# A change to a kernel

A Trainium2 kernel in Tile. Each change is traced through the code before it is run; then its result is given, and at the end why.

## The inputs

From the reference program:

~~~python
kernel_name = 'mk_flamingo_gated_d2_seqx_r4_57d6a2'
~~~

The reference program's inputs, by name, type and shape:

~~~text
x: float32 [8, 512, 512]
ctx_2048: float32 [8, 64, 512]
mask_BxS2_bk0: bool [8, 64]
g_xattn: float32 [2]
g_ffn: float32 [2]
L0_xattn_Wq: float32 [512, 512]
L0_xattn_Wg: float32 [512, 512]
L0_xattn_bg: float32 [512]
L0_xattn_Wkv: float32 [1024, 512]
L0_xattn_Wo: float32 [512, 512]
L0_ffn_proj1: float32 [2048, 512]
L0_ffn_proj1_bias: float32 [2048]
L0_ffn_proj2: float32 [512, 2048]
L0_ffn_proj2_bias: float32 [512]
L0_ffn_gate_w: float32 [512, 8]
L1_ffn_gate_weight: float32 [32, 512]
L1_ffn_gate_up_proj: float32 [32, 384, 512]
L1_ffn_down_proj: float32 [32, 512, 192]
L1_ffn_merge_groups: int32 [32]
L1_ffn_dominant_experts: int32 [8]
~~~

## The kernel

This version passes the check below.

~~~python
import math
from contextlib import ExitStack
import concourse.bass as bass
import concourse.tile as tile
from concourse import mybir
from concourse._compat import with_exitstack
from concourse.bass import ds, ts
from concourse.masks import make_identity
F32 = mybir.dt.float32
I32 = mybir.dt.int32
U8 = mybir.dt.uint8
BF16 = mybir.dt.bfloat16
AF = mybir.ActivationFunctionType
ALU = mybir.AluOpType
AX = mybir.AxisListType
PSUM = bass.MemoryType.PSUM
P = 128
B, S, D = 8, 512, 512
M = 64
NT = S // P
NC = D // P
HD = 32
DFF = 2048
NF = DFF // P
E, G, I = 32, 8, 192
NJ = G * I // P
LN_EPS = 1e-5
ATT_EPS = 1e-6
NEG = 1e30
H2 = 256
@with_exitstack
def flamingo_kernel(
    ctx: ExitStack,
    tc: tile.TileContext,
    x: bass.AP,
    ctx_in: bass.AP,
    mask: bass.AP,
    g_xattn: bass.AP,
    g_ffn: bass.AP,
    wq: bass.AP,
    wg: bass.AP,
    bg: bass.AP,
    wkv: bass.AP,
    wo: bass.AP,
    p1: bass.AP,
    b1: bass.AP,
    p2: bass.AP,
    b2: bass.AP,
    router: bass.AP,
    gu: bass.AP,
    dn: bass.AP,
    mg: bass.AP,
    de: bass.AP,
    out: bass.AP,
):
    nc = tc.nc
    stack = ctx.enter_context
    const = stack(tc.tile_pool(name="const", bufs=1))
    work = stack(tc.tile_pool(name="work", bufs=2))
    small = stack(tc.tile_pool(name="small", bufs=2))
    dram = stack(tc.tile_pool(name="dram", bufs=1, space=bass.MemoryType.DRAM))
    phase = ExitStack()
    awork = phase.enter_context(tc.tile_pool(name="attention", bufs=1))
    first = ExitStack()
    start = first.enter_context(tc.tile_pool(name="start", bufs=1))
    ps = phase.enter_context(tc.tile_pool(name="ps", bufs=4, space=PSUM))
    kvp = first.enter_context(tc.tile_pool(name="kvp", bufs=2, space=PSUM))
    bank = {"ps": ps}
    def psum(name):
        return bank["ps"].tile([P, 512], F32, tag="ps", name=name)
    def acc_bank(name):
        return bank["acc"].tile([P, 2, H2], F32, tag="acc", name=name)
    def temp(name):
        return work.tile([P, 512], F32, tag="t2", name=name, bufs=8)
    def halves(t):
        return t.rearrange("p (n t) -> p n t", t=H2)
    RING = 16
    def ring(name):
        return work.tile([P, 2, H2], F32, tag="ring", name=name, bufs=RING)
    xs = {}
    between = {
        (ph, b): dram.tile([P, NT, D], F32, tag=f"x_{ph}_{b}", name=f"x_{ph}_{b}")
        for ph in ("ff0", "ff1")
        for b in range(B)
    }
    def load_x(ph, b):
        t = work.tile([P, NT, D], F32, tag="x", name=f"x_{ph}{b}", bufs=3)
        if ph == "xa0":
            src = x[ts(b, S), :].rearrange("(t p) d -> p t d", p=P)
        else:
            src = between[ph, b]
        nc.sync.dma_start(out=t, in_=src)
        xs[ph, b] = t
    stores = []
    def flush():
        while stores:
            store_x(*stores.pop(0))
    def store_x(ph, b):
        t = xs.pop((ph, b))
        if ph == "ff1":
            for i in range(NT):
                nc.sync.dma_start(out=out[ds(b * S + i * P, P), :], in_=t[:, i, :])
        else:
            nc.sync.dma_start(out=between[{"xa0": "ff0", "ff0": "ff1"}[ph], b], in_=t)
    ctx_pairs = [start.tile([P, D], F32, tag=f"ctx{n}", name=f"ctx2_{n}") for n in range(B // 2)]
    w_kv = {}
    def load_ctx(pair):
        nc.sync.dma_start(out=ctx_pairs[pair], in_=ctx_in[ts(pair, P), :])
    def load_kv(what, at):
        for c in range(NC):
            t = ring(f"w_{what}{c}").rearrange("p n f -> p (n f)")
            nc.sync.dma_start(out=t, in_=wkv[ts(c, P), at : at + D])
            w_kv[what, c] = t
    load_ctx(0)
    load_kv("k", 0)
    load_x("xa0", 0)
    load_ctx(1)
    load_kv("v", D)
    load_ctx(2)
    load_ctx(3)
    ident = const.tile([P, P], F32, tag="ident", name="ident")
    make_identity(nc, ident)
    heads = awork.tile([P, HD], F32, tag="heads", name="heads")
    nc.vector.memset(heads, 0.0)
    for h in range(P // HD):
        nc.vector.memset(heads[ts(h, HD), ts(h, 8)], 1.0)
    neg_half = const.tile([P, NT], F32, tag="neg_half", name="neg_half")
    nc.vector.memset(neg_half, -0.5)
    bg_sb = const.tile([P, NC], F32, tag="bg", name="bg_sb")
    for c in range(NC):
        nc.gpsimd.dma_start(out=bg_sb[ts(c, HD), :], in_=bg.rearrange("(h e) c -> c e h", e=HD)[c])
    bg_half = const.tile([P, NC], F32, tag="bgh", name="bg_half")
    nc.vector.tensor_scalar(bg_half, bg_sb, 0.5, None, ALU.mult)
    gates_in = const.tile([P, 4], F32, tag="gates_in", name="gates_in")
    nc.gpsimd.dma_start(out=gates_in[:, 0:2], in_=g_xattn.partition_broadcast(P))
    nc.gpsimd.dma_start(out=gates_in[:, 2:4], in_=g_ffn.partition_broadcast(P))
    gates = const.tile([P, 4], F32, tag="gates", name="gates")
    nc.scalar.activation(gates, gates_in, AF.Tanh)
    gates_half = const.tile([P, 4], F32, tag="gates_half", name="gates_half")
    nc.vector.tensor_scalar(gates_half, gates, 0.5, None, ALU.mult)
    gate_xa0, gate_xa1, gate_ff0 = gates_half[:, 0:1], gates[:, 1:2], gates[:, 2:3]
    gate_ff1 = gates_half[:, 3:4]
    def combining(eng, w, gate):
        sub = ALU.subtract
        if gate is not None:
            for t in w[0:4]:
                eng.tensor_scalar(t, t, gate, None, ALU.mult)
                yield
        eng.tensor_tensor(w[5], w[3], w[1], sub)
        yield
        eng.tensor_tensor(w[1], w[1], w[0], sub)
        yield
        eng.tensor_tensor(w[4], w[3], w[1], sub)
        yield
        eng.tensor_tensor(w[6], w[2], w[4], sub)
        yield
    def combine(eng, w, gate):
        for _ in combining(eng, w, gate):
            pass
    def open_attention(name):
        t = awork.tile([P, 7, 2, H2], F32, tag=name, name=name)
        return [t[:, k] for k in range(7)]
    w_q, w_g, w_o = (open_attention(n) for n in ("w_q", "w_g", "w_o"))
    for half in range(2):
        for j in range(2):
            rows = wq.rearrange("(c p) f -> p c f", p=P)
            nc.sync.dma_start(out=w_q[2 * half + j], in_=rows[:, ts(half, 2), ts(j, H2)])
    raw_g = []
    for c in range(NC):
        raw_g.append(ring(f"raw_g{c}").rearrange("p n f -> p (n f)"))
        nc.sync.dma_start(out=raw_g[c], in_=wg[ts(c, P), :])
    rows = wo.rearrange("(c h e) f -> c h e f", c=NC, h=NC)
    for j in range(2):
        for h in range(NC):
            for c in range(NC):
                nc.sync.dma_start(
                    out=w_o[2 * (h // 2) + j][ts(c, HD), h % 2, :], in_=rows[c, h][:, ts(j, H2)]
                )
    load_x("xa0", 1)
    def order_gate():
        for c in range(NC):
            t = raw_g[c].rearrange("p (c h e) -> p h c e", c=NC, h=NC)
            for j in range(2):
                dst = w_g[2 * (c // 2) + j][:, c % 2, :].rearrange("p (h c e) -> p h c e", h=2, c=NC)
                nc.scalar.copy(dst, t[:, ts(j, 2)])
        combine(nc.gpsimd, w_g, None)
        combine(nc.gpsimd, w_o, gate_xa0)
    store = {
        (ph, kind, i, q): dram.tile([P, 2, H2], F32, tag=f"{ph}_{kind}{i}_{q}", name=f"{ph}_{kind}{i}_{q}")
        for ph, kind, n in (("ff0", "up", 4), ("ff0", "down", 4), ("ff1", "up", 6), ("ff1", "down", 3))
        for i in range(n)
        for q in range(7)
    }
    picked = []
    def pick_experts():
        for g in range(G):
            picked.append(nc.sync.value_load(de_sb[0:1, g : g + 1], min_val=0, max_val=E - 1))
    def pieces(lo, hi, cut):
        at = lo
        while at < hi:
            end = min(hi, (at // I + 1) * I, (at // cut + 1) * cut)
            yield at // I, at, end
            at = end
    def raw_p1(t, i):
        src = p1.rearrange("(c p) f -> p c f", p=P)
        for half in range(2):
            for j in range(2):
                nc.sync.dma_start(
                    out=t[2 * half + j],
                    in_=src[:, ts(half, 2), DFF // 2 * j + H2 * i : DFF // 2 * j + H2 * (i + 1)],
                )
    def raw_p2(t, i):
        src = p2.rearrange("(c p) f -> p c f", p=P)
        for half in range(2):
            for j in range(2):
                c = NF // 2 * half + 2 * i
                nc.sync.dma_start(out=t[2 * half + j], in_=src[:, c : c + 2, ts(j, H2)])
    def raw_gu(t, i):
        for g, lo, hi in pieces(H2 * i, H2 * (i + 1), H2):
            for j in range(2):
                at = j * I + lo - g * I
                for half in range(2):
                    nc.sync.dma_start(
                        out=t[2 * half + j][:, :, lo - H2 * i : hi - H2 * i],
                        in_=gu[ds(picked[g], 1), ts(half, H2), at : at + hi - lo].rearrange(
                            "o (c p) f -> p (o c) f", p=P
                        ),
                    )
    def raw_dn(t, i):
        for g, lo, hi in pieces(512 * i, 512 * (i + 1), P):
            c = lo // P - 4 * i
            for j in range(2):
                nc.sync.dma_start(
                    out=t[2 * (c // 2) + j][lo % P : (hi - 1) % P + 1, c % 2, :],
                    in_=dn[ds(picked[g], 1), lo - g * I : hi - g * I, ts(j, H2)].rearrange(
                        "o i h -> (o i) h"
                    ),
                )
    def build_weights(ph, tile7):
        todo = {
            "ff0": (("up", raw_p1, 4, None), ("down", raw_p2, 4, gate_ff0)),
            "ff1": (("up", raw_gu, 6, None), ("down", raw_dn, 3, gate_ff1)),
        }[ph]
        todo = [(kind, raw, i, gate) for kind, raw, n, gate in todo for i in range(n)]
        def load(kind, raw, i, gate):
            t = tile7(f"{ph}_{kind}{i}")
            raw(t, i)
            return t
        t = load(*todo[0])
        yield
        for n, (kind, raw, i, gate) in enumerate(todo):
            following = load(*todo[n + 1]) if n + 1 < len(todo) else None
            yield from combining(nc.gpsimd, t, gate)
            for q in range(7):
                nc.sync.dma_start(out=store[ph, kind, i, q], in_=t[q])
            yield
            t = following
    def normed(ph, b, tag):
        xb = xs[ph, b]
        xnT = work.tile([P, NC, S], F32, tag="xnT", name=f"xnT_{tag}")
        mv = small.tile([P, NT, 2], F32, tag="mv", name=f"mv_{tag}")
        for t in range(NT):
            st = small.tile([P, 6], F32, tag="st", name=f"st_{tag}_{t}")
            nc.vector.bn_stats(st, xb[:, t, :])
            nc.vector.bn_aggr(mv[:, t, :], st)
        var = small.tile([P, NT], F32, tag="var", name=f"var_{tag}")
        nc.vector.tensor_scalar(var, mv[:, :, 1], LN_EPS, None, ALU.add)
        rstd = small.tile([P, NT], F32, tag="rstd", name=f"rstd_{tag}")
        nc.gpsimd.tensor_tensor(rstd, var, neg_half, ALU.pow)
        if ph == "xa0":
            yield
        for t in range(NT):
            xn = work.tile([P, D], F32, tag="xn", name=f"xn_{tag}_{t}")
            nc.vector.tensor_scalar(
                xn, xb[:, t, :], mv[:, t, 0:1], rstd[:, t : t + 1], ALU.subtract, ALU.mult
            )
            pt = psum(f"pt_{tag}_{t}").rearrange("p (c q) -> p c q", q=P)
            for c in range(NC):
                nc.tensor.transpose(pt[:, c, :], xn[:, ts(c, P)], ident)
            nc.scalar.copy(xnT[:, :, ts(t, P)], pt)
            yield
        return xnT
    blocks = {}
    kv = {}
    def keys_values():
        ctxT, k, v = {}, {}, {}
        def transposed(pair):
            pt = psum(f"pctx_{pair}").rearrange("p (c q) -> p c q", q=P)
            for c in range(NC):
                nc.tensor.transpose(pt[:, c, :], ctx_pairs[pair][:, ts(c, P)], ident)
            ctxT[pair] = start.tile([P, NC, P], F32, tag="ctxT", name=f"ctxT_{pair}", bufs=2)
            nc.scalar.copy(ctxT[pair], pt)
        def projected(pair):
            pk, pv = psum(f"pk_{pair}"), psum(f"pv_{pair}")
            for p, what in ((pk, "k"), (pv, "v")):
                for c in range(NC):
                    nc.tensor.matmul(
                        p, lhsT=ctxT[pair][:, c, :], rhs=w_kv[what, c], start=c == 0, stop=c == NC - 1
                    )
            k[pair] = start.tile([P, D], F32, tag="k", name=f"k_{pair}", bufs=2)
            features(k[pair], pk, f"k_{pair}")
            v[pair] = start.tile([P, NC, P + HD], F32, tag="v", name=f"v_{pair}", bufs=2)
            nc.gpsimd.memset(v[pair][:, :, P : P + HD], 1.0)
            nc.scalar.copy(v[pair][:, :, 0:P], pv.rearrange("p (c q) -> p c q", q=P))
        def summed(pair):
            p = [kvp.tile([P, NC, H2], F32, tag="kv", name=f"pkv_{2 * pair + r}") for r in range(2)]
            for c in range(NC):
                for r in range(2):
                    rows = ts(r, M)
                    nc.tensor.matmul(
                        p[r][:, c, 0 : P + HD],
                        lhsT=k[pair][rows, ts(c, P)],
                        rhs=v[pair][rows, c, :],
                        start=True,
                        stop=True,
                    )
            for r in range(2):
                b = 2 * pair + r
                summary = awork.tile([P, NC, HD], F32, tag=f"summary{b}", name=f"summary_{b}")
                for h in range(NC):
                    nc.scalar.copy(summary[ts(h, HD)], p[r][ts(h, HD), :, ts(h, HD)])
                ksum = awork.tile([P, NC, HD], F32, tag=f"ksum{b}", name=f"ksum_{b}")
                nc.vector.tensor_tensor(
                    ksum, p[r][:, :, P : P + HD], heads.unsqueeze(1).to_broadcast([P, NC, HD]), ALU.mult
                )
                kv[b] = summary, ksum
        transposed(0)
        yield
        for pair in range(B // 2):
            if pair + 1 < B // 2:
                transposed(pair + 1)
            projected(pair)
            yield
            if pair:
                summed(pair - 1)
            yield
        summed(B // 2 - 1)
        yield
    def features(dst, src, tag):
        shape = [P, *src.shape[1:]]
        e = temp(f"fe_{tag}")
        if len(shape) == 3:
            e = halves(e)
        nc.scalar.activation(e, src, AF.Relu, scale=-1.0)
        nc.scalar.activation(e, e, AF.Exp, scale=-1.0)
        nc.vector.scalar_tensor_tensor(dst, src, 0.0, e, ALU.max, ALU.add)
    def prep_xa0(b):
        xnT = yield from normed("xa0", b, f"xa0_{b}")
        yield "last"
        blocks["xa0", b] = xnT, token_combinations("xa0", b, xnT)
    def token_combinations(ph, b, xnT):
        s = work.tile([P, 4, 2, H2], F32, tag="S", name=f"S_{ph}_{b}", bufs=1)
        a11, a12 = xnT[:, 0:2, 0:H2], xnT[:, 2:4, 0:H2]
        a21, a22 = xnT[:, 0:2, H2:S], xnT[:, 2:4, H2:S]
        nc.vector.tensor_tensor(s[:, 0], a21, a22, ALU.add)
        nc.vector.tensor_tensor(s[:, 1], s[:, 0], a11, ALU.subtract)
        nc.vector.tensor_tensor(s[:, 2], a11, a21, ALU.subtract)
        nc.vector.tensor_tensor(s[:, 3], a12, s[:, 1], ALU.subtract)
        return s
    def prep_ff0(b):
        yield
        xnT = yield from normed("ff0", b, f"ff0_{b}")
        xb = xs["ff0", b]
        for t in range(NT):
            nc.gpsimd.tensor_tensor(xb[:, t, :], xb[:, t, :], b2_sb, ALU.add)
        yield "last"
        blocks["ff0", b] = xnT, token_combinations("ff0", b, xnT)
    def cross_attention(b):
        xb = xs["ff1", b]
        c2 = hpool.tile([P, D], F32, tag="ctx", name=f"ctxd_{b}", bufs=2)
        for h in range(2):
            nc.gpsimd.dma_start(out=c2[ts(h, M), :], in_=ctx_in[ts(b, M), :])
        maskf = small.tile([P, M], F32, tag="maskf", name=f"maskf_{b}")
        nc.vector.tensor_copy(maskf, mask_sb[:, ts(b, M)])
        shift = small.tile([P, M], F32, tag="shift", name=f"shift_{b}")
        nc.vector.tensor_scalar(shift, maskf, 1.0, NEG, ALU.subtract, ALU.mult)
        gate = small.tile([P, 1], F32, tag="gate", name=f"gate_{b}")
        nc.vector.reduce_max(gate, maskf, AX.X)
        nc.vector.tensor_scalar(gate, gate, gate_xa1, None, ALU.mult)
        pt = psum(f"pctxd_{b}").rearrange("p (c q) -> p c q", q=P)
        for c in range(NC):
            nc.tensor.transpose(pt[:, c, 0:M], c2[0:M, ts(c, P)], ident[0:M, 0:M])
        ctxT = hpool.tile([P, NC, M], F32, tag="ctxdT", name=f"ctxdT_{b}", bufs=1)
        nc.scalar.copy(ctxT, pt[:, :, 0:M])
        xnT = yield from normed("ff1", b, f"xa1_{b}")
        psc = psum(f"psc_{b}")[:, 0 : NT * M].rearrange("p (t m) -> p t m", m=M)
        for t in range(NT):
            for c in range(NC):
                nc.tensor.matmul(
                    psc[:, t, :],
                    lhsT=xnT[:, c, ts(t, P)],
                    rhs=ctxT[:, c, :],
                    start=c == 0,
                    stop=c == NC - 1,
                )
        sc = hpool.tile([P, NT, M], F32, tag="sc", name=f"sc_{b}", bufs=1)
        nc.vector.scalar_tensor_tensor(
            sc, psc, 1.0 / math.sqrt(D), maskf.unsqueeze(1).to_broadcast([P, NT, M]), ALU.mult, ALU.mult
        )
        nc.vector.tensor_tensor(sc, sc, shift.unsqueeze(1).to_broadcast([P, NT, M]), ALU.add)
        top = small.tile([P, NT], F32, tag="top", name=f"top_{b}")
        nc.vector.tensor_reduce(top, sc, AX.X, ALU.max, negate=True)
        yield
        total = small.tile([P, NT], F32, tag="total", name=f"total_{b}")
        for t in range(NT):
            nc.scalar.activation(
                sc[:, t, :], sc[:, t, :], AF.Exp, bias=top[:, t : t + 1], accum_out=total[:, t : t + 1]
            )
        coef = small.tile([P, NT], F32, tag="coef", name=f"coef_{b}")
        nc.vector.reciprocal(coef, total)
        nc.vector.tensor_scalar(coef, coef, gate, None, ALU.mult)
        yield
        pe = psum(f"pe_{b}")[:, 0 : 2 * P].rearrange("p (u q) -> p u q", q=P)
        for u in range(NT // 2):
            nc.tensor.transpose(
                pe[:, u, :], sc[:, ts(u, 2), :].rearrange("p t m -> p (t m)"), ident
            )
        eT = hpool.tile([P, NT // 2, P], F32, tag="eT", name=f"eT_{b}", bufs=1)
        nc.scalar.copy(eT, pe)
        yield
        for t in range(NT):
            pr = psum(f"pr_{b}_{t}")
            half = ts(t % 2, M)
            nc.tensor.matmul(pr, lhsT=eT[half, t // 2, :], rhs=c2[half, :], start=True, stop=True)
            nc.vector.scalar_tensor_tensor(
                xb[:, t, :], pr, coef[:, t : t + 1], xb[:, t, :], ALU.mult, ALU.add
            )
            if t % 2:
                yield
    def prep_ff1(b):
        yield
        yield from cross_attention(b)
        xnT = yield from normed("ff1", b, f"ff1_{b}")
        pl = psum(f"pl_{b}")[:, 0 : NT * E].rearrange("p (t e) -> p t e", e=E)
        for t in range(NT):
            for c in range(NC):
                nc.tensor.matmul(
                    pl[:, t, :],
                    lhsT=xnT[:, c, ts(t, P)],
                    rhs=router_sb[:, c, :],
                    start=c == 0,
                    stop=c == NC - 1,
                )
        top = small.tile([P, NT], F32, tag="rtop", name=f"rtop_{b}")
        nc.vector.tensor_reduce(top, pl, AX.X, ALU.max, negate=True)
        pr = work.tile([P, NT, E], F32, tag="router", name=f"router_{b}", bufs=1)
        for t in range(NT):
            nc.scalar.activation(pr[:, t, :], pl[:, t, :], AF.Exp, bias=top[:, t : t + 1])
        yield
        best = small.tile([P, NT, 8], F32, tag="best", name=f"best_{b}")
        rest = work.tile([P, NT, E], F32, tag="rest", name=f"rest_{b}", bufs=1)
        for t in range(NT):
            nc.vector.max(best[:, t, :], pr[:, t, :])
            nc.vector.match_replace(rest[:, t, :], best[:, t, :], pr[:, t, :], 0.0)
        total = small.tile([P, NT], F32, tag="rtotal", name=f"rtotal_{b}")
        nc.vector.tensor_reduce(total, best, AX.X, ALU.add)
        nc.vector.reciprocal(total, total)
        nc.vector.tensor_tensor(pr, pr, rest, ALU.subtract)
        nc.vector.tensor_tensor(pr, pr, total.unsqueeze(2).to_broadcast([P, NT, E]), ALU.mult)
        yield
        parts = work.tile([P, NT, 3, E], BF16, tag="parts", name=f"parts_{b}", bufs=1)
        for k in range(3):
            nc.vector.tensor_copy(parts[:, :, k, :], pr)
            if k < 2:
                nc.vector.tensor_tensor(pr, pr, parts[:, :, k, :], ALU.subtract)
        pw = bank["ps"].tile([P, 1024], BF16, tag="ps", name=f"pw_{b}")
        for t in range(NT):
            nc.tensor.transpose(
                pw[0 : 3 * E, ts(t, P)], parts[:, t].rearrange("p k e -> p (k e)"), ident_bf
            )
        weights = work.tile([3 * E, S], BF16, tag="weights", name=f"weights_{b}", bufs=2)
        nc.scalar.copy(weights, pw[0 : 3 * E, 0:S])
        yield "last"
        blocks["ff1", b] = xnT, token_combinations("ff1", b, xnT), weights
    ident_bf = const.tile([P, P], BF16, tag="ident_bf", name="ident_bf")
    nc.vector.tensor_copy(ident_bf, ident)
    ORDER = (1, 2, 6, 5, 7, 4, 3)
    SLOT = {1: 0, 2: 2, 3: 3, 4: 6, 5: 1, 6: 4, 7: 5}
    BANK = {1: "x", 6: "x", 7: "x", 4: "x", 5: "w", 3: "w", 2: "z"}
    OPENS = (1, 5, 2)
    class Unit:
        banks: dict
        def step(self, m):
            name = BANK[m]
            if m in OPENS:
                self.banks[name] = acc_bank(f"{name}_{self.tag}")
            self.product(m, self.banks[name])
            self.after(m, self.banks[name])
        def weights(self, m):
            return ring_w.pop((self.ph, self.kind, self.b, self.i, m))
        def mark(self, m, k):
            return dict(start=m in OPENS and k == 0, stop=True, skip_group_check=True)
    class Up(Unit):
        kind = "up"
        def __init__(self, ph, b, i):
            self.ph, self.b, self.i, self.tag = ph, b, i, f"{ph}_{b}_{i}"
            self.banks, self.s = {}, {}
        def product(self, m, p):
            xnT, s = blocks[self.ph, self.b][0:2]
            (w,) = self.weights(m)
            for n in range(2):
                for c in range(2):
                    moving = {
                        1: xnT[:, c, 0:H2],
                        2: xnT[:, 2 + c, 0:H2],
                        4: xnT[:, 2 + c, H2:S],
                        5: s[:, 0, c, :],
                        6: s[:, 1, c, :],
                        7: s[:, 2, c, :],
                        3: s[:, 3, c, :],
                    }[m]
                    nc.tensor.matmul(
                        p[:, n, :],
                        lhsT=w[:, c, ts(n, P)],
                        rhs=moving,
                        **self.mark(m, 2 * n + c),
                    )
        def after(self, m, p):
            if m in (1, 6, 7):
                self.s[m] = halves(temp(f"u{m}_{self.tag}"))
                nc.scalar.copy(self.s[m], p)
            if m == 2:
                self.part(1, 1, p, self.s[1])
            if m == 7:
                self.part(2, 2, self.banks["w"], self.s[7])
            if m == 4:
                self.part(2, 1, p, None)
            if m == 3:
                self.part(1, 2, p, self.s[6])
    inner = {}
    def combine_inner(at, prefix=""):
        a11, a12, a21, a22, s1, s2 = (inner[prefix + k][:, at, :] for k in INNER)
        nc.vector.tensor_tensor(s1, a21, a22, ALU.add)
        nc.vector.tensor_tensor(s2, s1, a11, ALU.subtract)
        nc.vector.tensor_tensor(a21, a11, a21, ALU.subtract)
    INNER = ("a11", "a12", "a21", "a22", "s1", "s2")
    def open_inner(ph, b, n):
        for k in INNER:
            inner[k] = hpool.tile([P, n, H2], F32, tag=k, name=f"{k}_{ph}_{b}")
    class Ff0Up(Up):
        def part(self, r, c, p, s):
            if (r, c) == (1, 1) and self.i == 0:
                open_inner("ff0", self.b, NF // 2)
            h = inner[f"a{r}{c}"][:, ts(self.i, 2), :]
            if s is not None:
                nc.vector.tensor_tensor(h, p, s, ALU.add)
                p = h
            for n in range(2):
                f = NF // 2 * (c - 1) + 2 * self.i + n
                nc.scalar.activation(h[:, n, :], p[:, n, :], AF.Gelu, bias=b1_sb[:, f : f + 1])
            if (r, c) == (1, 2):
                combine_inner(ts(self.i, 2))
    class Ff1Up(Up):
        def part(self, r, c, p, s):
            if (r, c) == (1, 1):
                if self.i == 0:
                    open_inner("ff1", self.b, NJ // 2)
                self.g = {}
            if c == 1:
                g = halves(temp(f"g{r}_{self.tag}"))
                th = halves(temp(f"th{r}_{self.tag}"))
                if s is not None:
                    nc.vector.tensor_tensor(g, p, s, ALU.add)
                    p = g
                nc.scalar.activation(th, p, AF.Tanh, scale=0.5)
                pw = halves(psum(f"pw{r}_{self.tag}"))
                weights = blocks["ff1", self.b][2]
                for n in range(2):
                    nc.tensor.matmul(
                        pw[:, n, :],
                        lhsT=member[:, ts(2 * self.i + n, P)],
                        rhs=weights[:, ts(r - 1, H2)],
                        start=True,
                        stop=True,
                    )
                nc.vector.scalar_tensor_tensor(g, th, 1.0, p, ALU.add, ALU.mult)
                nc.vector.tensor_tensor(g, g, pw, ALU.mult)
                self.g[r] = g
                if r == 2:
                    h = inner["a2" + "12"[self.i % 2]][:, ts(self.i // 2, 2), :]
                    nc.vector.tensor_tensor(h, self.up22, g, ALU.mult)
            else:
                h = inner[f"a{r}" + "12"[self.i % 2]][:, ts(self.i // 2, 2), :]
                u = halves(temp(f"up{r}_{self.tag}"))
                nc.vector.tensor_tensor(u, p, s, ALU.add)
                if r == 2:
                    self.up22 = u
                else:
                    nc.vector.tensor_tensor(h, u, self.g[1], ALU.mult)
                    if self.i % 2:
                        combine_inner(ts(self.i // 2, 2))
    class Down(Unit):
        kind, i, prefix = "down", 0, ""
        def __init__(self, ph, b, chunks):
            self.ph, self.b, self.chunks, self.tag, self.banks = ph, b, chunks, f"{ph}_{b}_down", {}
        def product(self, m, p):
            names = {1: "a11", 2: "a12", 4: "a22", 5: "s1", 6: "s2", 7: "a21", 3: "s2"}
            if m == 1:
                self.inner = {k: inner[self.prefix + k] for k in INNER}
            a = self.inner[names[m]]
            w = self.weights(m)
            for k in range(self.chunks):
                for t in range(2):
                    nc.tensor.matmul(
                        p[:, t, :],
                        lhsT=a[:, k, ts(t, P)],
                        rhs=w[k // 2][:, k % 2, :],
                        **self.mark(m, 2 * k + t),
                    )
        def after(self, m, p):
            xb = xs[self.ph, self.b]
            parts = {1: (1, 1), 2: (1, 1), 6: (1, 2), 7: (2, 2), 4: (2, 1), 3: (1, 2)}
            todo = [(parts[m], p)] if m in parts else []
            if m == 7:
                todo.append(((2, 2), self.banks["w"]))
            for (r, c), src in todo:
                dst = xb[:, ts(r - 1, 2), ts(c - 1, H2)]
                nc.vector.tensor_tensor(dst, src, dst, ALU.add)
            if m == 6:
                s2, a12 = self.inner["s2"], self.inner["a12"]
                nc.vector.tensor_tensor(s2, a12, s2, ALU.subtract)
            if m == 3:
                stores.append((self.ph, self.b))
    class QUp(Up):
        ph, i = "xa0", 0
        def __init__(self, b):
            super().__init__("xa0", b, 0)
            self.tag = f"q{b}"
            self.q = aunits.tile([P, NC, S], F32, tag="q", name=f"q_{b}", bufs=2)
        def weights(self, m):
            return (w_q[SLOT[m]],)
        def part(self, r, c, p, s):
            if s is not None:
                t = halves(temp(f"qs{r}{c}_{self.tag}"))
                nc.vector.tensor_tensor(t, p, s, ALU.add)
                p = t
            features(self.q[:, ts(c - 1, 2), ts(r - 1, H2)], p, f"{r}{c}_{self.tag}")
    class GUp(Up):
        def __init__(self, b):
            super().__init__("xa0", b, 1)
            self.tag = f"g{b}"
            self.th = aunits.tile([P, NC, S], F32, tag="th", name=f"th_{b}")
        def weights(self, m):
            return (w_g[SLOT[m]],)
        def part(self, r, c, p, s):
            dst = self.th[:, ts(c - 1, 2), ts(r - 1, H2)]
            if s is not None:
                nc.vector.tensor_tensor(dst, p, s, ALU.add)
                p = dst
            for n in range(2):
                f = 2 * (c - 1) + n
                nc.scalar.activation(dst[:, n, :], p[:, n, :], AF.Tanh, bias=bg_half[:, f : f + 1], scale=0.5)
    def denominators(b, q, parts):
        pd = psum(f"pd_{b}")
        for c in range(NC):
            nc.tensor.matmul(pd[ts(c, HD), :], lhsT=kv[b][1][:, c, :], rhs=q[:, c, :], start=True, stop=True)
        z = temp(f"z_{b}")
        nc.vector.tensor_scalar(z, pd, ATT_EPS, None, ALU.add)
        yield
        for r in range(2):
            nc.vector.reciprocal(z[:, ts(r, H2)], z[:, ts(r, H2)])
            yield
        for k in range(2):
            nc.scalar.copy(parts, z)
            yield
            nc.vector.scalar_tensor_tensor(
                parts if k else z, parts, beyond[:, k : k + 1], z, ALU.mult, ALU.add
            )
        yield
    def attend(b, q, th, parts):
        summary = kv[b][0]
        for h in range(NC):
            pz = psum(f"pz{h}_{b}")
            nc.tensor.matmul(pz, lhsT=spread[:, h, :], rhs=parts, start=True, stop=True)
            nc.vector.scalar_tensor_tensor(th[:, h, :], th[:, h, :], 1.0, pz, ALU.add, ALU.mult)
        pn = [psum(f"pn{h}_{b}") for h in range(NC)]
        for c in range(NC):
            for h in range(NC):
                rows = ts(h, HD)
                nc.tensor.matmul(
                    pn[h][ts(c, HD), :], lhsT=summary[rows, c, :], rhs=q[rows, c, :], start=True, stop=True
                )
        a = aunits.tile([P, 2, 2, 2, H2], F32, tag="a", name=f"a_{b}")
        for h in range(NC):
            nc.vector.tensor_tensor(
                a[:, :, h // 2, h % 2, :], halves(th[:, h, :]), halves(pn[h]), ALU.mult
            )
        for k in ("s1", "s2"):
            inner["x" + k] = aunits.tile([P, 2, H2], F32, tag=k, name=f"{k}_xa0_{b}")
        for r in range(2):
            for c in range(2):
                inner[f"xa{r + 1}{c + 1}"] = a[:, r, c]
        combine_inner(slice(0, 2), "x")
    class ODown(Down):
        def __init__(self, b):
            super().__init__("xa0", b, 2)
            self.prefix = "x"
        def weights(self, m):
            return (w_o[SLOT[m]],)
    late = []
    def steps(units):
        for u in units:
            for m in ORDER[:5]:
                yield u, m
                if m == 1:
                    yield from late
                    late.clear()
            late.extend((u, k) for k in ORDER[5:])
    work_list = (
        [("xa0", b, prep_xa0(b)) for b in range(B)]
        + [("ff0", b, prep_ff0(b)) for b in range(B)]
        + [("ff1", b, prep_ff1(b)) for b in range(B)]
    )
    ready = set()
    def some(prep):
        if prep not in ready and next(prep, None) == "last":
            ready.add(prep)
    keys = keys_values()
    prep = work_list[0][2]
    next(keys)
    next(prep)
    for n, _ in enumerate(keys):
        if n == 0:
            combine(nc.vector, w_q, None)
        if n == 1:
            order_gate()
        if n >= 1:
            some(prep)
    spread = awork.tile([P, NC, P], BF16, tag="spread", name="spread")
    spread_f = start.tile([P, NC, NC, HD], F32, tag="spread_f", name="spread_f")
    nc.gpsimd.memset(spread_f, 1.0)
    for sign, base in ((1, 0), (-1, 2)):
        nc.gpsimd.affine_select(
            out=spread_f,
            in_=spread_f,
            compare_op=ALU.is_ge,
            fill=0.0,
            base=base,
            pattern=[[-8 * sign, NC], [-HD * sign, NC], [0, HD]],
            channel_multiplier=sign,
        )
    nc.gpsimd.tensor_copy(spread, spread_f.rearrange("p h c e -> p h (c e)"))
    beyond_j = start.tile([P, 2, P // 8], F32, tag="beyond_j", name="beyond_j")
    nc.gpsimd.memset(beyond_j, -1.0)
    for sign, base in ((1, -1), (-1, 7)):
        nc.gpsimd.affine_select(
            out=beyond_j,
            in_=beyond_j,
            compare_op=ALU.is_ge,
            fill=0.0,
            base=base,
            pattern=[[-1 if sign > 0 else 0, 2], [-8 * sign, P // 8]],
            channel_multiplier=sign,
        )
    beyond = const.tile([P, 2], F32, tag="beyond", name="beyond")
    nc.vector.tensor_reduce(beyond, beyond_j, AX.X, ALU.add)
    b1_sb = const.tile([P, NF], F32, tag="b1", name="b1_sb")
    nc.gpsimd.dma_start(out=b1_sb, in_=b1)
    b2_sb = const.tile([P, D], F32, tag="b2", name="b2_sb")
    nc.gpsimd.dma_start(out=b2_sb, in_=b2.partition_broadcast(P))
    nc.vector.tensor_scalar(b2_sb, b2_sb, gate_ff0, None, ALU.mult)
    mask_sb = const.tile([P, B * M], U8, tag="mask", name="mask_sb")
    nc.gpsimd.dma_start(out=mask_sb, in_=mask.partition_broadcast(P))
    router_sb = const.tile([P, NC, E], F32, tag="router", name="router_sb")
    nc.gpsimd.dma_start(out=router_sb, in_=router.rearrange("(c p) e -> p c e", p=P))
    de_sb = const.tile([1, G], I32, tag="de", name="de_sb")
    nc.sync.dma_start(out=de_sb, in_=de)
    mg_i = const.tile([3 * E, 1], I32, tag="mg_i", name="mg_i")
    for k in range(3):
        nc.gpsimd.dma_start(out=mg_i[ts(k, E), :], in_=mg)
    mg_f = const.tile([3 * E, 1], F32, tag="mg_f", name="mg_f")
    nc.vector.tensor_copy(mg_f, mg_i)
    member = const.tile([3 * E, G * I], BF16, tag="member", name="member")
    numbers = start.tile([3 * E, G * I], F32, tag="numbers", name="numbers", bufs=1)
    nc.gpsimd.iota(
        numbers.rearrange("e (g i) -> e g i", i=I),
        pattern=[[1, G], [0, I]],
        base=0,
        channel_multiplier=0,
        allow_small_or_imprecise_dtypes=True,
    )
    nc.vector.tensor_scalar(member, numbers, mg_f, None, ALU.is_equal)
    first.close()
    bank["acc"] = phase.enter_context(tc.tile_pool(name="acc", bufs=4, space=PSUM, reuse_waits="tile"))
    aunits = phase.enter_context(tc.tile_pool(name="attention_units", bufs=1, reuse_waits="tile"))
    for _ in prep:
        pass
    builder = build_weights("ff0", lambda name: [ring(f"raw_{name}_{q}") for q in range(7)])
    done = None
    for b in range(B):
        prep = work_list[b + 1][2]
        q = QUp(b)
        for n, (u, m) in enumerate(steps([q])):
            u.step(m)
            if n == 4:
                flush()
            if n % 2:
                next(builder, None)
        if 1 <= b and b + 1 < B:
            load_x("xa0", b + 1)
        if b == B - 1:
            load_x("ff0", 0)
        if done is not None:
            attend(*done)
        g = GUp(b)
        for n, (u, m) in enumerate(steps([g])):
            u.step(m)
            if n % 2:
                next(builder, None)
            if n in (3, 5):
                some(prep)
        parts = aunits.tile([P, S], BF16, tag="zparts", name=f"zparts_{b}")
        den = denominators(b, q.q, parts)
        if not done:
            for _ in den:
                pass
        for n, (u, m) in enumerate(steps([ODown(done[0])] if done else [])):
            u.step(m)
            next(den, None)
            if n in (0, 2, 4):
                some(prep)
            if n % 2:
                next(builder, None)
        for _ in den:
            pass
        for _ in prep:
            pass
        done = b, q.q, g.th, parts
    for _ in builder:
        pass
    attend(*done)
    for u, m in [*steps([ODown(B - 1)]), *late]:
        u.step(m)
    late.clear()
    flush()
    phase.close()
    bank.update(
        ps=stack(tc.tile_pool(name="ff_ps", bufs=3, space=PSUM, reuse_waits="tile")),
        acc=stack(tc.tile_pool(name="ff_acc", bufs=5, space=PSUM, reuse_waits="tile")),
    )
    hpool = stack(tc.tile_pool(name="inner", bufs=1, reuse_waits="tile"))
    build = ExitStack()
    buildp = build.enter_context(tc.tile_pool(name="build", bufs=2, reuse_waits="tile"))
    def build_tiles(name):
        t = buildp.tile([P, 7, 2, H2], F32, tag="build", name=f"build_{name}")
        return [t[:, q] for q in range(7)]
    pick_experts()
    builder = build_weights("ff1", build_tiles)
    def units_of(ph, b):
        if ph == "ff0":
            return [Ff0Up(ph, b, i) for i in range(4)] + [Down(ph, b, NF // 2)]
        return [Ff1Up(ph, b, i) for i in range(6)] + [Down(ph, b, NJ // 2)]
    plan = []
    for n in range(B, 3 * B):
        plan += [(u, m, n) for u, m in steps(units_of(*work_list[n][0:2]))]
    plan += [(u, m, 3 * B - 1) for u, m in late]
    ring_w = {}
    def load_steps():
        for u, m, _ in plan:
            key = (u.ph, u.kind, u.b, u.i, m)
            ring_w[key] = []
            for i in [u.i] if u.kind == "up" else range(u.chunks // 2):
                t = ring(f"w_{u.ph}_{u.kind}_{u.b}_{i}_{m}")
                nc.sync.dma_start(out=t, in_=store[u.ph, u.kind, i, SLOT[m]])
                ring_w[key].append(t)
                yield
    loads = load_steps()
    for _ in range(RING):
        next(loads)
    at, held = None, False
    for u, m, n in plan:
        if n != at:
            if at is not None and n < 3 * B:
                for _ in work_list[n][2]:
                    pass
            at, k, held = n, 0, False
        u.step(m)
        for _ in range(1 if u.kind == "up" else u.chunks // 2):
            next(loads, None)
        k += 1
        if k == 6:
            flush()
        if k % 4 == 0:
            next(builder, None)
        if n + 1 == 3 * B:
            continue
        ph2, b2_, prep = work_list[n + 1]
        if k == 4:
            load_x(ph2, b2_)
        if held:
            if u.kind == "down" and u.b == work_list[n][1] and m == 2:
                for _ in prep:
                    pass
            continue
        every = 6 if ph2 == "ff0" else 2 if u.ph == "ff1" else 1
        if k > 5 and k % every == 0 and next(prep, None) == "last":
            held = True
    flush()
    build.close()
def kernel(**inputs):
    import numpy as np
    import concourse.bacc as bacc
    from concourse.bass_utils import run_bass_kernel_spmd
    a = {k: np.asarray(v) for k, v in inputs.items()}
    laid_out = {
        "x": a["x"].reshape(B * S, D),
        "ctx": a["ctx_2048"].reshape(B * M, D),
        "mask": a["mask_BxS2_bk0"].reshape(1, B * M),
        "g_xattn": a["g_xattn"].reshape(1, 2),
        "g_ffn": a["g_ffn"].reshape(1, 2),
        "wq": a["L0_xattn_Wq"].T,
        "wg": a["L0_xattn_Wg"].T,
        "bg": a["L0_xattn_bg"].reshape(NC, P).T,
        "wkv": a["L0_xattn_Wkv"].T,
        "wo": a["L0_xattn_Wo"].T,
        "p1": a["L0_ffn_proj1"].T,
        "b1": a["L0_ffn_proj1_bias"].reshape(NF, P).T,
        "p2": a["L0_ffn_proj2"].T,
        "b2": a["L0_ffn_proj2_bias"].reshape(1, D),
        "router": a["L1_ffn_gate_weight"].T,
        "gu": a["L1_ffn_gate_up_proj"].transpose(0, 2, 1),
        "dn": a["L1_ffn_down_proj"].transpose(0, 2, 1),
        "mg": a["L1_ffn_merge_groups"].reshape(E, 1),
        "de": a["L1_ffn_dominant_experts"].reshape(1, G),
    }
    nc = bacc.Bacc("TRN2", target_bir_lowering=False, num_devices=1)
    arrays, args = {}, []
    for name, v in laid_out.items():
        v = np.ascontiguousarray(v)
        arrays[f"in_{name}"] = v
        args.append(
            nc.dram_tensor(f"in_{name}", v.shape, U8 if v.dtype == bool else mybir.dt.from_np(v.dtype), kind="ExternalInput").ap()
        )
    args.append(nc.dram_tensor("out", (B * S, D), F32, kind="ExternalOutput").ap())
    with tile.TileContext(nc) as tc:
        flamingo_kernel(tc, *args)
    r = run_bass_kernel_spmd(nc, [arrays], core_ids=[0])
    return np.asarray(r.results[0]["out"]).reshape(B, S, D)
~~~

## The check

Each version is built for the chip and then run in the instruction-level simulator with its race detector on. The run must end, and the outputs must be finite and agree with the reference within bounds. A version can fail by a data race, a semaphore race, a deadlock, NaN or inf, wrong values, a read of memory that it has not written, or a refusal by the build. The simulator fills memory that was never written with NaN and refuses most reads of bytes that still belong to an earlier tile. Tile gives a tile its slot at its first write; tiles of one tag take their slots in the order in which the code first writes them, while other ready work may be reordered; a deadlock over slots is found when the kernel is built.

## Change 1, to the kernel above

~~~diff
--- before.py
+++ after.py
@@ -383,16 +383,23 @@
         ctxT = hpool.tile([P, NC, M], F32, tag="ctxdT", name=f"ctxdT_{b}", bufs=1)
         nc.scalar.copy(ctxT, pt[:, :, 0:M])
         xnT = yield from normed("ff1", b, f"xa1_{b}")
-        psc = psum(f"psc_{b}")[:, 0 : NT * M].rearrange("p (t m) -> p t m", m=M)
-        for t in range(NT):
-            for c in range(NC):
+        pst = psum(f"pst_{b}")[:, 0:H2]
+        for c in range(NC):
+            for r in range(2):
                 nc.tensor.matmul(
-                    psc[:, t, :],
-                    lhsT=xnT[:, c, ts(t, P)],
-                    rhs=ctxT[:, c, :],
+                    pst[ts(r, M), :],
+                    lhsT=ctxT[:, c, :],
+                    rhs=xnT[:, c, :].rearrange("p (u r q) -> p r u q", u=2, r=2)[:, r],
                     start=c == 0,
                     stop=c == NC - 1,
                 )
+        scT = hpool.tile([P, H2], F32, tag="scT", name=f"scT_{b}", bufs=1)
+        nc.scalar.copy(scT, pst)
+        yield
+        psc = psum(f"psc_{b}")[:, 0:H2]
+        for u in range(2):
+            nc.tensor.transpose(psc[:, ts(u, P)], scT[:, ts(u, P)], ident)
+        psc = psc.rearrange("p (t m) -> p t m", m=M)
         sc = hpool.tile([P, NT, M], F32, tag="sc", name=f"sc_{b}", bufs=1)
         nc.vector.scalar_tensor_tensor(
             sc, psc, 1.0 / math.sqrt(D), maskf.unsqueeze(1).to_broadcast([P, NT, M]), ALU.mult, ALU.mult
@@ -431,16 +438,22 @@
         yield
         yield from cross_attention(b)
         xnT = yield from normed("ff1", b, f"ff1_{b}")
-        pl = psum(f"pl_{b}")[:, 0 : NT * E].rearrange("p (t e) -> p t e", e=E)
-        for t in range(NT):
-            for c in range(NC):
+        plt = psum(f"plt_{b}")[:, 0:P]
+        for c in range(NC):
+            for t in range(NT):
                 nc.tensor.matmul(
-                    pl[:, t, :],
-                    lhsT=xnT[:, c, ts(t, P)],
-                    rhs=router_sb[:, c, :],
+                    plt[ts(t, E), :],
+                    lhsT=router_sb[:, c, :],
+                    rhs=xnT[:, c, ts(t, P)],
                     start=c == 0,
                     stop=c == NC - 1,
                 )
+        lT = work.tile([P, P], F32, tag="lT", name=f"lT_{b}", bufs=1)
+        nc.scalar.copy(lT, plt)
+        yield
+        pl = psum(f"pl_{b}")[:, 0 : NT * E]
+        nc.tensor.transpose(pl, lT, ident)
+        pl = pl.rearrange("p (t e) -> p t e", e=E)
         top = small.tile([P, NT], F32, tag="rtop", name=f"rtop_{b}")
         nc.vector.tensor_reduce(top, pl, AX.X, ALU.max, negate=True)
         pr = work.tile([P, NT, E], F32, tag="router", name=f"router_{b}", bufs=1)
@@ -458,18 +471,30 @@
         nc.vector.tensor_tensor(pr, pr, rest, ALU.subtract)
         nc.vector.tensor_tensor(pr, pr, total.unsqueeze(2).to_broadcast([P, NT, E]), ALU.mult)
         yield
-        parts = work.tile([P, NT, 3, E], BF16, tag="parts", name=f"parts_{b}", bufs=1)
+        wg_e = work.tile([P, G, E], F32, tag="wg_e", name=f"wg_e_{b}")
+        w = small.tile([P, NT, G], F32, tag="w", name=f"w_{b}")
+        for t in range(NT):
+            if t:
+                wg_e = work.tile([P, G, E], F32, tag="wg_e", name=f"wg_e_{b}_{t}")
+            nc.gpsimd.tensor_tensor(
+                wg_e, of_group, pr[:, t, :].unsqueeze(1).to_broadcast([P, G, E]), ALU.mult
+            )
+            nc.vector.tensor_reduce(w[:, t, :], wg_e, AX.X, ALU.add)
+        parts = work.tile([P, NT, 2, 4, G], BF16, tag="parts", name=f"parts_{b}", bufs=1)
+        nc.gpsimd.memset(parts, 0.0)
         for k in range(3):
-            nc.vector.tensor_copy(parts[:, :, k, :], pr)
+            nc.vector.tensor_copy(parts[:, :, 0, k, :], w)
             if k < 2:
-                nc.vector.tensor_tensor(pr, pr, parts[:, :, k, :], ALU.subtract)
+                nc.vector.tensor_tensor(w, w, parts[:, :, 0, k, :], ALU.subtract)
+        nc.vector.tensor_copy(parts[:, :, 1], parts[:, :, 0])
+        yield
         pw = bank["ps"].tile([P, 1024], BF16, tag="ps", name=f"pw_{b}")
         for t in range(NT):
             nc.tensor.transpose(
-                pw[0 : 3 * E, ts(t, P)], parts[:, t].rearrange("p k e -> p (k e)"), ident_bf
+                pw[0 : 2 * E, ts(t, P)], parts[:, t].rearrange("p n k g -> p (n k g)"), ident_bf
             )
-        weights = work.tile([3 * E, S], BF16, tag="weights", name=f"weights_{b}", bufs=2)
-        nc.scalar.copy(weights, pw[0 : 3 * E, 0:S])
+        weights = work.tile([2 * E, S], BF16, tag="weights", name=f"weights_{b}", bufs=2)
+        nc.scalar.copy(weights, pw[0 : 2 * E, 0:S])
         yield "last"
         blocks["ff1", b] = xnT, token_combinations("ff1", b, xnT), weights
     ident_bf = const.tile([P, P], BF16, tag="ident_bf", name="ident_bf")
@@ -551,6 +576,19 @@
             if (r, c) == (1, 2):
                 combine_inner(ts(self.i, 2))
     class Ff1Up(Up):
+        def spread_weights(self):
+            weights = blocks["ff1", self.b][2]
+            self.pw = [halves(psum(f"pw{r}_{self.tag}")) for r in range(2)]
+            for n in range(2):
+                for r in range(2):
+                    rows = ts(r, E)
+                    nc.tensor.matmul(
+                        self.pw[r][:, n, :],
+                        lhsT=member[rows, ts(2 * self.i + n, P)],
+                        rhs=weights[rows, ts(r, H2)],
+                        start=True,
+                        stop=True,
+                    )
         def part(self, r, c, p, s):
             if (r, c) == (1, 1):
                 if self.i == 0:
@@ -563,18 +601,10 @@
                     nc.vector.tensor_tensor(g, p, s, ALU.add)
                     p = g
                 nc.scalar.activation(th, p, AF.Tanh, scale=0.5)
-                pw = halves(psum(f"pw{r}_{self.tag}"))
-                weights = blocks["ff1", self.b][2]
-                for n in range(2):
-                    nc.tensor.matmul(
-                        pw[:, n, :],
-                        lhsT=member[:, ts(2 * self.i + n, P)],
-                        rhs=weights[:, ts(r - 1, H2)],
-                        start=True,
-                        stop=True,
-                    )
+                if r == 1:
+                    self.spread_weights()
                 nc.vector.scalar_tensor_tensor(g, th, 1.0, p, ALU.add, ALU.mult)
-                nc.vector.tensor_tensor(g, g, pw, ALU.mult)
+                nc.vector.tensor_tensor(g, g, self.pw[r - 1], ALU.mult)
                 self.g[r] = g
                 if r == 2:
                     h = inner["a2" + "12"[self.i % 2]][:, ts(self.i // 2, 2), :]
@@ -740,20 +770,28 @@
             channel_multiplier=sign,
         )
     nc.gpsimd.tensor_copy(spread, spread_f.rearrange("p h c e -> p h (c e)"))
-    beyond_j = start.tile([P, 2, P // 8], F32, tag="beyond_j", name="beyond_j")
-    nc.gpsimd.memset(beyond_j, -1.0)
-    for sign, base in ((1, -1), (-1, 7)):
-        nc.gpsimd.affine_select(
-            out=beyond_j,
-            in_=beyond_j,
-            compare_op=ALU.is_ge,
-            fill=0.0,
-            base=base,
-            pattern=[[-1 if sign > 0 else 0, 2], [-8 * sign, P // 8]],
-            channel_multiplier=sign,
+    def modulo(n):
+        t = start.tile([P, P // n], F32, tag=f"mod_{n}", name=f"mod_{n}_terms")
+        nc.gpsimd.iota(
+            t, pattern=[[-n, P // n]], base=0, channel_multiplier=1, allow_small_or_imprecise_dtypes=True
         )
+        for sign, base in ((1, 0), (-1, n - 1)):
+            nc.gpsimd.affine_select(
+                out=t,
+                in_=t,
+                compare_op=ALU.is_ge,
+                fill=0.0,
+                base=base,
+                pattern=[[-n * sign, P // n]],
+                channel_multiplier=sign,
+            )
+        r = start.tile([P, 1], F32, tag=f"mod{n}", name=f"mod{n}")
+        nc.vector.tensor_reduce(r, t, AX.X, ALU.add)
+        return r
+    mod8 = modulo(8)
     beyond = const.tile([P, 2], F32, tag="beyond", name="beyond")
-    nc.vector.tensor_reduce(beyond, beyond_j, AX.X, ALU.add)
+    for k in range(2):
+        nc.vector.tensor_scalar(beyond[:, k : k + 1], mod8, float(k), -1.0, ALU.is_gt, ALU.mult)
     b1_sb = const.tile([P, NF], F32, tag="b1", name="b1_sb")
     nc.gpsimd.dma_start(out=b1_sb, in_=b1)
     b2_sb = const.tile([P, D], F32, tag="b2", name="b2_sb")
@@ -765,13 +803,17 @@
     nc.gpsimd.dma_start(out=router_sb, in_=router.rearrange("(c p) e -> p c e", p=P))
     de_sb = const.tile([1, G], I32, tag="de", name="de_sb")
     nc.sync.dma_start(out=de_sb, in_=de)
-    mg_i = const.tile([3 * E, 1], I32, tag="mg_i", name="mg_i")
-    for k in range(3):
-        nc.gpsimd.dma_start(out=mg_i[ts(k, E), :], in_=mg)
-    mg_f = const.tile([3 * E, 1], F32, tag="mg_f", name="mg_f")
+    mg_i = start.tile([P, E], I32, tag="mg_i", name="mg_i")
+    nc.gpsimd.dma_start(out=mg_i, in_=mg.rearrange("e o -> o e").partition_broadcast(P))
+    mg_f = start.tile([P, E], F32, tag="mg_f", name="mg_f")
     nc.vector.tensor_copy(mg_f, mg_i)
-    member = const.tile([3 * E, G * I], BF16, tag="member", name="member")
-    numbers = start.tile([3 * E, G * I], F32, tag="numbers", name="numbers", bufs=1)
+    of_group = const.tile([P, G, E], F32, tag="of_group", name="of_group")
+    for g in range(G):
+        nc.vector.tensor_scalar(of_group[:, g, :], mg_f, float(g), None, ALU.is_equal)
+    used = start.tile([P, 1], F32, tag="used", name="used")
+    nc.vector.tensor_scalar(used, modulo(32), 24.0, None, ALU.is_lt)
+    member = const.tile([2 * E, G * I], BF16, tag="member", name="member")
+    numbers = start.tile([2 * E, G * I], F32, tag="numbers", name="numbers", bufs=1)
     nc.gpsimd.iota(
         numbers.rearrange("e (g i) -> e g i", i=I),
         pattern=[[1, G], [0, I]],
@@ -779,7 +821,9 @@
         channel_multiplier=0,
         allow_small_or_imprecise_dtypes=True,
     )
-    nc.vector.tensor_scalar(member, numbers, mg_f, None, ALU.is_equal)
+    nc.vector.tensor_scalar(
+        member, numbers, mod8[0 : 2 * E], used[0 : 2 * E], ALU.is_equal, ALU.mult
+    )
     first.close()
     bank["acc"] = phase.enter_context(tc.tile_pool(name="acc", bufs=4, space=PSUM, reuse_waits="tile"))
     aunits = phase.enter_context(tc.tile_pool(name="attention_units", bufs=1, reuse_waits="tile"))
~~~

### Trace

1. Hunks in order.
- H1: scores are computed transposed into `pst` (tag `ps`, [128, 256]), copied to the new `scT`, and transposed back into `psc`; one new `yield`.
- H2: router logits are computed transposed into `plt` [128, 128], copied to the new `lT`, and transposed into `pl`; one new `yield`.
- H3: group weights `w` come from `of_group` and `wg_e`; `parts` becomes [P,4,2,4,8]; `weights` shrinks to 64 rows; one new `yield`.
- H4, H5: `spread_weights` takes two `ps` tiles at `part(1,1)`; `self.pw[1]` is read at `part(2,1)`.
- H6: `modulo`, `mod8`, and a new `beyond`.
- H7, H8: `of_group`, `used`, and `member` [64, 1536].

2. H1 layout. `lhsT=ctxT[:, c, :]` is [128, 64], and the rhs for r holds token tiles t = 2u + r, 256 columns in two runs of 128. So `pst[64r+m, 128u+q]` is the score of token tile 2u+r, row q, against key m. Transposing block u gives `psc[q, 128u+64r+m]`, and with `(t m)` this is t = 2u + r. For u=1, r=1 the column is 192+m and t=3, as before.

Do the interleaved groups clear each other's written-bits? The Trainium skill, "PSUM — Partial Sum Buffer", states that a first matmul clears the bank only on the quadrants it writes. r=0 writes quadrants 0 and 1 and r=1 writes 2 and 3, so the groups are independent. The scalar copy reads all 128 partitions by 256 columns, and all of them are written.

3. H2 layout. `plt[32t+e, q]` gives one quadrant per t, starting at 0, 32, 64 and 96, so `start=c == 0` clears only its own group. All operands start at SBUF partition 0, so there is one row tile. The transpose gives `pl[q, 32t+e]`, which matches `(t e)`. The readers of `pst` and `plt` come before the new yields, so neither tile is held across one.

4. H3 and H6–H8 values.
- `modulo(n)`: iota gives p − nj; the selects keep p − nj ≥ 0 and n − 1 − p + nj ≥ 0, which leaves one term. For p=21, n=8, j=2 survives with 5.
- `beyond[:,0]` is −1 where p%8 ≥ 1 and `beyond[:,1]` where p%8 ≥ 2. The old selects gave p − 8j − 1 − k ≥ 0 and 7 − p + 8j ≥ 0, the same sets.
- A `parts` row is 32n + 8k + g. `member[p]` is 1 where the column group equals p%8 and p%32 < 24. For row 45: n=1, k=1, g=5, used. The k=3 rows are zeroed by the memset and by `used`.
- Rows `ts(r, E)` sum the three bf16 parts of `w` for tokens `ts(r, H2)`, the same quantity as the old sum over experts.
- The transposes fill `pw[0:64, 0:512]` with even, aligned runs, and the copy reads exactly that.
- `of_group`, `mod8` and `used` are written before `first.close()`; `of_group` lives in `const`.
- GpSimd's operands `of_group`, `pr` and `wg_e` are all in SBUF.
- The first `wg_e` is written at t=0, and two slots alternate with the reduce.

The arithmetic holds throughout.

5. H4 banks. r=0 and r=1 are different row tiles (partitions 0–31 and 32–63). They write `self.pw[0]` and `self.pw[1]`, two live tiles in two banks. Within one bank n=1's start clears n=0's bits but not its data, and nothing accumulates afterwards.

6. SBUF growth per partition is `scT` 1024, `lT` 512, `wg_e` 2048, `of_group` 1024 and `w` 256, less 256 in `parts`: about 4.5 KiB.

Pool totals:
- `work`: t2 16, ring 32, x 24, xnT 16, xn 4, S 8, router and rest 1, weights 2, parts 0.5, lT 0.5, wg_e 2, so 106 KiB.
- `const`: about 9 KiB; `small`: about 2.5 KiB.
- ff phase: `inner` 48+4+1+1+1+1 = 56 and `build` 28, about 202 KiB in all.
- Attention phase: `attention` 42+8+1 = 51 and `attention_units` 16+8+8+4+1 = 37, about 206 KiB.

In bytes the attention phase is work 108544, const 9484, small about 2700, attention 52352 and units 37888, giving 210968. The opening phase replaces units with `start` (8192+4096+4096+5120+2048+6144+384 = 30080), which is smaller. The Trainium skill, "SBUF — State Buffer", gives about 208 KiB usable. The margin is near 2 KiB before padding: tight, but under.

7. H4/H5 slot lifetime. `ff_ps` has `bufs=3`. The order is `ORDER = (1, 2, 6, 5, 7, 4, 3)`, with 4 and 3 run late, after the next unit's m=1. `self.pw[1]` is written at m=2 and read at m=4, five steps later. For a block n after the first, k=1 is u0.m1, k=2,3 are the late steps, k=4..7 are u0.m2,6,5,7, k=8 is u1.m1, k=9 is u0.m4, k=10 is u0.m3, and k=11 is u1.m2. So `pw[1]` holds one slot for k=4..9, 11..16 and so on. It is released before the next unit's pair is written, so the units alone need two slots. The prep runs at even k > 5 (`every = 2`), mostly inside these windows.

8. What does the prep hold meanwhile? Each case counts `ps` tiles live with `pw[1]`.
- Second prep step: `pctxd` is written and copied, then `pt` of t=0 is written and copied. Each is released by a ScalarE copy issued directly after it.
- Last `normed` yield to the new yield: `pst` only.
- `psc`: read by the `scalar_tensor_tensor` before its yield.
- `pe`: copied at once.
- `pr_{b}_{t}`: two per step, each read by the next VectorE line. The step after t=3 continues into `normed`.
- `plt` is copied before its yield, and the prep's `pw` before `yield "last"`.
- `pl`: read by `tensor_reduce` and four Exp activations before `yield`.

No prep tile crosses a yield. In program order at most `pw[1]` and one more tile are needed, and the pair at m=2 needs two free slots with nothing else live.

9. Could slot rotation still close a cycle? At the k=6 and k=8 prep steps up to three tiles follow `pw[1]` before its reader at k=9, for example `pctxd`, `pt0` and `pt1`. Under fixed round-robin the third would need `pw[1]`'s slot, while the reader's m=4 matmuls follow it in program order. Tile, however, gives each tile a slot from the free pool at its first write, so the two remaining slots cycle among the short-lived tiles. Even a stalled prep tile does not block u0.m4, whose matmuls write the already open `acc` bank x; besides that, `part(2,1)` writes only tiles of tag `t2` and of the pool `inner`. For `t2` (8 slots) the change adds no tile and moves none.

10. Do the three extra yields break the hand-over of `blocks`? The prep now has 24 steps up to "last": 1, 4 (normed), 1, 1, 1, 1, 2, 4, 1, 1, 1, 1 and "last" come to 20, which corrects the count. At `every = 2` from k=6 the twentieth falls at k=44.

An ff1 block has 7 units: u5.m1 is at k=36, Down.m1 at k=43, u5's late steps at 44 and 45, and Down.m2 at 46. `held` becomes true at k=44. At k=46 the test `u.kind == "down" ... m == 2` drains the prep, and the single `S` slot is rewritten after u5.m3 at k=45 has read it. For the ff0 to ff1 crossing `every = 1` reaches "last" at k=25, before Down.m2 at k=32. A missed test would still be covered by the drain at `n != at`. The hand-over fits.

11. Weighing. The layouts, written-bits and constants check out, and no read lacks a writer. Two risks remain: the slot held by `self.pw[1]` across five steps in a pool of three, and a 2 KiB SBUF margin. The riskiest new access is `tensor_tensor(g, g, self.pw[r - 1], ALU.mult)` at m=4. It is closed by `if r == 1: self.spread_weights()` writing the tile earlier in the same unit, and by every prep tile being released before its yield. The version is expected to pass.

Verdict before the run: it passes the check (chance of passing: 77 in 100).

### Result

The version passed the check. It also gave the right result on a Trainium2 chip.

## Why change 1 passed

A near version failed with a data race:

~~~text
PsumBankConflict: PSUM bank conflict (core 0): PE WRITE(pg_0_7238) and the earlier PE WRITE(pg_0_7238) both use PSUM bank 1, partitions 0-31, and nothing orders them: the earlier instruction is PE instruction #2964 and engine PE is only synchronized with PE instructions through #2959. PSUM collision: two Tensor Engine matmuls from different row tiles (stationary operands at SBUF partitions 0 and 32, tiling mode 32x128) write the same PSUM bank quadrant (partitions 0-127 and 0-127) without ordering. The PE array runs different row tiles of one tiling mode concurrently; on trn2 this is NRT error 1004 (PSUM_COLLISION) at 4 or more fp32 columns per matmul and silently wrong sums at 1-2 columns.
[cut]
~~~

From that version to this one (the hunks that bear on the fault; 3 others are left out):

~~~diff
--- before.py
+++ after.py
@@ -472,22 +472,32 @@
         nc.vector.tensor_tensor(pr, pr, total.unsqueeze(2).to_broadcast([P, NT, E]), ALU.mult)
         yield
-        pt = psum(f"pwt_{b}")[:, 0:P]
-        nc.tensor.transpose(pt, pr.rearrange("p t e -> p (t e)"), ident)
-        wT = work.tile([P, P], F32, tag="lT", name=f"wT_{b}", bufs=1)
-        nc.scalar.copy(wT, pt)
-        yield
-        pg = psum(f"pg_{b}")
+        wg_e = work.tile([P, G, E], F32, tag="wg_e", name=f"wg_e_{b}")
+        w = small.tile([P, NT, G], F32, tag="w", name=f"w_{b}")
         for t in range(NT):
-            rows = ts(t, E)
-            nc.tensor.matmul(pg[:, ts(t, P)], lhsT=to_group[rows, :], rhs=wT[rows, :], start=True, stop=True)
-        weights = work.tile([P, S], BF16, tag="weights", name=f"weights_{b}", bufs=2)
-        rest = temp(f"wrest_{b}")
-        nc.scalar.copy(weights, pg)
-        nc.vector.scalar_tensor_tensor(rest, weights, beyond_part[:, 0:1], pg, ALU.mult, ALU.add)
-        yield
-        nc.scalar.copy(weights, rest)
-        nc.vector.scalar_tensor_tensor(weights, weights, beyond_part[:, 1:2], rest, ALU.mult, ALU.add)
+            if t:
+                wg_e = work.tile([P, G, E], F32, tag="wg_e", name=f"wg_e_{b}_{t}")
+            nc.gpsimd.tensor_tensor(
+                wg_e, of_group, pr[:, t, :].unsqueeze(1).to_broadcast([P, G, E]), ALU.mult
+            )
+            nc.vector.tensor_reduce(w[:, t, :], wg_e, AX.X, ALU.add)
+        parts = work.tile([P, NT, 2, 4, G], BF16, tag="parts", name=f"parts_{b}", bufs=1)
+        nc.gpsimd.memset(parts, 0.0)
+        for k in range(3):
+            nc.vector.tensor_copy(parts[:, :, 0, k, :], w)
+            if k < 2:
+                nc.vector.tensor_tensor(w, w, parts[:, :, 0, k, :], ALU.subtract)
+        nc.vector.tensor_copy(parts[:, :, 1], parts[:, :, 0])
+        yield
+        pw = bank["ps"].tile([P, 1024], BF16, tag="ps", name=f"pw_{b}")
+        for t in range(NT):
+            nc.tensor.transpose(
+                pw[0 : 2 * E, ts(t, P)], parts[:, t].rearrange("p n k g -> p (n k g)"), ident_bf
+            )
+        weights = work.tile([2 * E, S], BF16, tag="weights", name=f"weights_{b}", bufs=2)
+        nc.scalar.copy(weights, pw[0 : 2 * E, 0:S])
         yield "last"
         blocks["ff1", b] = xnT, token_combinations("ff1", b, xnT), weights
+    ident_bf = const.tile([P, P], BF16, tag="ident_bf", name="ident_bf")
+    nc.vector.tensor_copy(ident_bf, ident)
     ORDER = (1, 2, 6, 5, 7, 4, 3)
     SLOT = {1: 0, 2: 2, 3: 3, 4: 6, 5: 1, 6: 4, 7: 5}
@@ -567,4 +577,17 @@
                 combine_inner(ts(self.i, 2))
     class Ff1Up(Up):
+        def spread_weights(self):
+            weights = blocks["ff1", self.b][2]
+            self.pw = [halves(psum(f"pw{r}_{self.tag}")) for r in range(2)]
+            for n in range(2):
+                for r in range(2):
+                    rows = ts(r, E)
+                    nc.tensor.matmul(
+                        self.pw[r][:, n, :],
+                        lhsT=member[rows, ts(2 * self.i + n, P)],
+                        rhs=weights[rows, ts(r, H2)],
+                        start=True,
+                        stop=True,
+                    )
         def part(self, r, c, p, s):
             if (r, c) == (1, 1):
@@ -579,17 +602,8 @@
                     p = g
                 nc.scalar.activation(th, p, AF.Tanh, scale=0.5)
-                pw = halves(psum(f"pw{r}_{self.tag}"))
-                weights = blocks["ff1", self.b][2]
-                for n in range(2):
-                    rows = ts(2 * r - 2 + n, E)
-                    nc.tensor.matmul(
-                        pw[:, n, :],
-                        lhsT=member[rows, ts(2 * self.i + n, P)],
-                        rhs=weights[rows, ts(r - 1, H2)],
-                        start=True,
-                        stop=True,
-                    )
+                if r == 1:
+                    self.spread_weights()
                 nc.vector.scalar_tensor_tensor(g, th, 1.0, p, ALU.add, ALU.mult)
-                nc.vector.tensor_tensor(g, g, pw, ALU.mult)
+                nc.vector.tensor_tensor(g, g, self.pw[r - 1], ALU.mult)
                 self.g[r] = g
                 if r == 2:
~~~

The riskiest place is `spread_weights`. Its matmuls take 32-row operands, `member[rows, ...]` and `weights[rows, ...]` with `rows = ts(r, E)`, so r=0 and r=1 are different row tiles, each writing all 128 output partitions.

The deciding rule is in the Trainium skill, "PSUM — Partial Sum Buffer": different row tiles may not access one bank at the same time, and software must keep them apart. The message agrees.

The line that keeps it right is `self.pw = [halves(psum(f"pw{r}_{self.tag}")) for r in range(2)]`: one live tile, hence one bank, per row tile. `attend` does the same with `pn[h]`.

The near version broke the rule with `nc.tensor.matmul(pg[:, ts(t, P)], lhsT=to_group[rows, :], rhs=wT[rows, :], ...)`: four row tiles into the single tile `pg`. The message names `pg_0_7238` and stationary operands at partitions 0 and 32, which are t=0 and t=1. Disjoint columns do not help. At 128 columns per matmul the message gives error 1004 on trn2 (not run on a chip).

This version forms the group sums with `wg_e` and `tensor_reduce`, and its `pw` transposes all read from partition 0. The near version's `rows = ts(2 * r - 2 + n, E)` into one `pw` is likely the same fault (not run); `spread_weights` removes it.

The trace in hindsight. Step 5 decided it: two row tiles, two banks.

Step 6 is false in its bytes. "const 9484" is 8136, "small about 2700" is 1880, "giving 210968" is 208800, so the "margin is near 2 KiB" is about 4,000 bytes before padding. The last term of `start`, 384, is 348, so 30080 is 30044. The phase totals of about 202 and 206 KiB are about 200 and 204 KiB.

Step 9's example "`pctxd`, `pt0` and `pt1`" at k=6 and k=8 is false. k=6 runs only the opening `yield`, k=8 writes `pctxd` and the first `pt`, and the second `pt` comes at k=10, after the reader. Three tiles do fall in k=25..30: `pr` for t=2 and t=3, then one `pt`. Step 10's "24 steps" is false; the 20 that it then counts is right.

Step 9's "does not block u0.m4" rested on a guess about scheduling. The result settles both doubts: the three `ff_ps` slots and the SBUF space suffice.

To carry over. When a change cuts the contraction to 32-row slices of one operand, list the start partition of each matmul's `lhsT` and check that matmuls with different starts write different PSUM tiles, not different columns of one tile.
